# A change to a kernel

A Trainium2 kernel in raw Bass. Each change is traced through the code before it is run; then its result is given, and at the end why.

## The kernel

This version passes the check below. Parts that the changes do not touch are left out, as marked.

~~~python
from contextlib import ExitStack
import numpy as np
import concourse.bass as bass
from concourse import mybir
P = 128
F32 = mybir.dt.float32
F32R = mybir.dt.float32r
ALU = mybir.AluOpType
ACT = mybir.ActivationFunctionType
AX_X = mybir.AxisListType.X
BANK = 512
EPS = 1e-5
# ... lines 13 to 17 left out
    def after(self, instruction, by=1):
        instruction.then_inc(self.sem, by)
        self.value += by
        return self.sem, self.value
def wait(engine, *events):
    for event in events:
        if event is not None:
            engine.wait_ge(*event)
# ... lines 26 to 28 left out
    def sbuf(self, name, shape, dtype=F32):
        return self.stack.enter_context(self.nc.sbuf_tensor(self.prefix + name, shape, dtype))
    def psum(self, name, shape):
        return self.stack.enter_context(self.nc.psum_tensor(self.prefix + name, shape, F32))
    def semaphore(self, name):
        return Counted(self.stack.enter_context(self.nc.semaphore(self.prefix + name)))
def newton_rsqrt(dve, done, out, guess, value, tmp):
    wait(dve, done.after(dve.tensor_tensor(tmp, guess, guess, ALU.mult)))
    wait(dve, done.after(dve.tensor_tensor(tmp, tmp, value, ALU.mult)))
    wait(dve, done.after(dve.tensor_scalar(tmp, tmp, -0.5, 1.5, ALU.mult, ALU.add)))
# ... lines 39 to 41 left out
def mamba_phase(nc, t, x1_dram, bc_dram, mv1, wsum):
    B, L, D = t["x"].shape
    TT = L // 2
    KD = D // P
    DI = t["W_out"].shape[0]
    M = DI // P
    R = t["W_dt"].shape[0]
    N = t["A_log"].shape[1]
    Q = N // 4
    TAPS = t["conv_w"].shape[1]
    DA = 2
    PAIRS = M // 2
    SLOTS = 4 * PAIRS
    assert TT <= P and 2 * L <= BANK and R + 2 * N <= P
    pe, act, dve, pool, sp = nc.tensor, nc.scalar, nc.vector, nc.gpsimd, nc.sync
    with ExitStack() as stack:
        mem = Memory(nc, stack, "a_")
# ... lines 59 to 68 left out
        ident = mem.sbuf("ident", [P, P])
        log_small = mem.sbuf("log_small", [P, 1])
        series_bias = mem.sbuf("series_bias", [P, 1])
        xt = [mem.sbuf(f"xt{i}", [TT, 2, D]) for i in range(3)]
        h = mem.sbuf("h", [TT, 2, D])
        stats = mem.sbuf("stats", [TT, 2, 6])
# ... lines 75 to 81 left out
        hT = mem.sbuf("hT", [P, KD, L])
# ... lines 83 to 95 left out
        S = {n: mem.semaphore(n) for n in (
            "w", "xin0", "xin1", "xin2", "xout0", "xout1", "xout2", "piece0", "piece1", "bcst", "bc0", "bc1", "bc2", "bc3",
            "const", "dve", "act", "pool", "work", "y_ps",
            "dA", "dbx", "u", "scan", "hc", "evac", "xs_done", "zs_done")}
# ... lines 100 to 102 left out
        for dst, src in (
            (w_out[:], t["W_out"].rearrange("(m p) d -> p m d", p=P)),
            (w_x[:], t["W_x"].rearrange("(m p) r -> p m r", p=P)),
            (w_dt[:], t["W_dt"]),
            (a_neg[:], t["A_log"].rearrange("(m p) n -> p m n", p=P)),
            (norm_w[:], t["norm_w"]), (conv_w[:], t["conv_w"].rearrange("(m p) k -> p m k", p=P)),
# ... lines 109 to 115 left out
        S["const"].after(dve.tensor_scalar(a_neg[:], a_neg[:], -1.0, None, ALU.mult))
# ... lines 117 to 123 left out
        for engine in (pe, act, dve, pool):
            wait(engine, weights, consts)
        ev = {}
        def got(*key):
            assert key in ev or min(key[1:]) < 0, key
            return ev.get(key)
        def load_x(b):
            wait(sp, got("x1_stored", b - 3))
            ev["x", b] = S[f"xin{b % 3}"].after(
                sp.dma_start(xt[b % 3][:], t["x"][b].rearrange("(i p) d -> p i d", p=TT)), 16)
        def row_stats(b):
            wait(dve, got("x", b))
            for i in range(2):
                e = S["dve"].after(dve.bn_stats(stats[:, i, :], xt[b % 3][:, i, :]))
            wait(dve, e)
            for i in range(2):
                e = S["dve"].after(dve.bn_aggr(mv[:, i, :], stats[:, i, :]))
            wait(dve, e)
            e = S["dve"].after(dve.tensor_scalar(squares[:, 0, :], mv[:, :, 1], EPS, None, ALU.add))
            wait(dve, e)
            e = S["dve"].after(dve.reciprocal(ntmp[:, 0, :], squares[:, 0, :]))
            wait(dve, e)
            e = S["dve"].after(dve.tensor_tensor(ntmp[:, 1, :], ntmp[:, 0, :], mv[:, :, 1], ALU.mult))
            wait(dve, e)
            ev["squares", b] = S["dve"].after(dve.tensor_scalar(squares[:, 1, :], ntmp[:, 1, :], EPS, None, ALU.add))
# ... lines 149 to 165 left out
                ev["res", b] = S["dve"].after(dve.tensor_scalar(
                    xt[b % 3][:, i, :], xt[b % 3][:, i, :], gain[:, 0, i:i + 1], gain[:, 1, i:i + 1],
                    ALU.mult, ALU.subtract))
        freed = [None] * 6
        turn = [0]
        def next_bank():
            bank = turn[0] % 6
            turn[0] += 1
            wait(pe, freed[bank])
            return bank
        def transpose_h(b):
            wait(pe, got("h", b))
            for half in range(2):
                bank = ev["hT_bank", b, half] = next_bank()
                for k in range(2 * half, 2 * half + 2):
                    for i in range(2):
                        col = (k % 2) * L + i * TT
                        mm = pe.transpose(work[:, bank, col:col + TT], h[:, i, k * P:(k + 1) * P], ident[0:TT, 0:TT])
                ev["hT_ps", b, half] = ev["hT_read", b] = S["work"].after(mm)
        def scale_hT(b):
            for k in range(KD):
                bank = ev["hT_bank", b, k // 2]
                wait(dve, got("hT_ps", b, k // 2), got("part", b - 1, 1))
                ev["hT", b] = freed[bank] = S["dve"].after(dve.tensor_scalar(
                    hT[:, k, :], work[:, bank, (k % 2) * L:(k % 2 + 1) * L], norm_w[:, k:k + 1], None, ALU.mult))
        def project(b, name, pair):
            first = 2 * pair + (M if name == "z_ps" else 0)
            wait(pe, got("hT", b))
# ... lines 194 to 225 left out
        def silus(b):
            wait(act, *(got("conv", b, p) for p in range(PAIRS)), got("z", b), got("dbx_all", b - 2))
# ... lines 228 to 230 left out
        def x_dbl(b):
            wait(pe, got("xs", b))
            bank = ev["xd_bank", b] = next_bank()
            for m in range(M):
                mm = pe.matmul(work[0:R + 2 * N, bank, 0:L], w_x[:, m, :], xs[b % 2][:, m, :],
                               start=(m == 0), stop=(m == M - 1))
            ev["xd_ps", b] = S["work"].after(mm)
        def keep_xd(b):
            bank = ev["xd_bank", b]
            wait(dve, got("xd_ps", b), got("dt_ps", b - 1, PAIRS - 1), got("bc_stored", b - 1))
            ev["xd", b] = freed[bank] = S["dve"].after(dve.tensor_copy(xd[:], work[0:R + 2 * N, bank, 0:L]))
            wait(sp, ev["xd", b])
            ev["bc_stored", b] = S["bcst"].after(sp.dma_start(bc_dram[b], xd[R:R + 2 * N, :]), 16)
        def spread_bc(b, q):
            wait(sp, got("bc_stored", b), got("hc", b * SLOTS + q - 4))
            for dst, row in ((bmat[q], q * Q), (cmat[q], N + q * Q)):
                src = bc_dram[b, row:row + Q, :].partition_broadcast(P)
                ev["bc", b, q] = S[f"bc{q}"].after(sp.dma_start(dst[:], src), 16)
        def dt_raw(b):
            wait(pe, got("xd", b))
            for pair in range(PAIRS):
                bank = ev["dt_bank", b, pair] = next_bank()
                for j in range(2):
                    m = 2 * pair + j
                    mm = pe.matmul(work[:, bank, j * L:(j + 1) * L], w_dt[:, m * P:(m + 1) * P], xd[0:R, :],
                                   start=True, stop=True)
                ev["dt_ps", b, pair] = S["work"].after(mm)
        def softplus_tables(b):
            for pair in range(PAIRS):
                wait(act, got("dt_ps", b, pair), got("xs", b))
                bank = ev["dt_bank", b, pair]
# ... lines 262 to 267 left out
            wait(act, e, got("z_ps", b, PAIRS - 1), got("o_ps", b - 2))
            ev["log", b] = S["act"].after(act.activation(yT[b % 2][:], conv[:], ACT.Ln, bias=1.0))
            square_half(b, 0)
        def square_half(b, half):
            wait(act, got("part", b, 0) if half else None)
            ev["square", b, half] = S["act"].after(act.activation(
                hT[:], conv[:, half * PAIRS:(half + 1) * PAIRS, :], ACT.Square, scale=3.0 ** -0.5, bias=series_bias[:]))
        def softplus_relu(b):
            for pair in range(PAIRS):
                bank = ev["dt_bank", b, pair]
# ... lines 278 to 282 left out
        def softplus_series(b, half):
            tiles = slice(half * PAIRS, (half + 1) * PAIRS)
            wait(dve, ev["square", b, half])
# ... lines 286 to 288 left out
            ev["part", b, half] = S["dve"].after(dve.scalar_tensor_tensor(
                out=dt[b % 2][:, tiles, :], in0=hT[:], scalar=LOG1P_SMALL * (LOG1P_SMALL ** 2 / 3 - LOG1P_SMALL / 2 + 1),
                in1=dt[b % 2][:, tiles, :], op0=ALU.min, op1=ALU.add))
        def softplus_sum(b):
            wait(dve, ev["log", b])
            e = S["dve"].after(dve.tensor_scalar(yT[b % 2][:], yT[b % 2][:], log_small[:], 0.0, ALU.subtract, ALU.max))
            wait(dve, e, ev["part", b, 1])
# ... lines 296 to 325 left out
        def sum_states(g):
            turn_of, q = g // 4, g % 4
            wait(pe, got("hc", g), got("y", turn_of - 2) if q == 0 else None)
            for n in range(Q):
                for j in range(2):
                    mm = pe.matmul(yps[:, turn_of % 2, j * L:(j + 1) * L], ident[:], hs[g % 3][:, j, n, :],
# ... lines 332 to 334 left out
        def add_y(b, pair):
            turn_of = b * PAIRS + pair
            dst = yT[b % 2][:, 2 * pair:2 * pair + 2, :]
# ... lines 338 to 340 left out
        def gate(b):
            wait(pool, got("y", b * PAIRS + PAIRS - 1), got("zs", b))
            ev["gated", b] = S["pool"].after(pool.tensor_tensor(yT[b % 2][:], yT[b % 2][:], zs[b % 2][:], ALU.mult))
        def out_proj(b, i, part):
            wait(pe, got("gated", b))
            bank = ev["o_bank", b, i] = ev["o_bank", b, i] if part else next_bank()
            for m in range(part * PAIRS, (part + 1) * PAIRS):
                mm = pe.matmul(work[0:TT, bank, :], yT[b % 2][:, m, i * TT:(i + 1) * TT], w_out[:, m, :],
                               start=(m == 0), stop=(m == M - 1))
            if part:
                ev["o_ps", b, i] = ev["o_ps", b] = S["work"].after(mm)
        def add_residual(b, i):
            bank = ev["o_bank", b, i]
            wait(dve, got("o_ps", b, i), got("res", b))
# ... lines 355 to 363 left out
            wait(sp, e)
# ... lines 365 to 369 left out
        def load_piece(n):
            wait(sp, got("wsum", n - 2))
# ... lines 372 to 376 left out
        steps = [
            (-24, load_x), (-23, row_stats), (-21, guess_rsqrt), (-21, normalise), (-20, transpose_h), (-19, scale_hT),
            *((p - 18, lambda b, p=p: project(b, "x_ps", p)) for p in range(PAIRS)),
            *((p - 16, lambda b, p=p: last_tap(b, p)) for p in range(PAIRS)),
            *((p - 16, lambda b, p=p: older_taps(b, p)) for p in range(PAIRS)),
            *((p - 14, lambda b, p=p: project(b, "z_ps", p)) for p in range(PAIRS)),
            *((p - 12, lambda b, p=p: keep_z(b, p)) for p in range(PAIRS)),
# ... lines 384 to 387 left out
            (SLOTS + 2, gate),
            *((SLOTS + 4 + 2 * i + part, lambda b, i=i, part=part: out_proj(b, i, part))
              for i in range(2) for part in range(2)),
            *((SLOTS + 6 + 2 * i, lambda b, i=i: add_residual(b, i)) for i in range(2)),
        ]
        for slot in range(-24, B * SLOTS + SLOTS):
            for b in range(B):
                at = slot - b * SLOTS
                if 1 <= at <= SLOTS:
                    sum_states(b * SLOTS + at - 1)
                if 0 <= at < SLOTS:
                    chunk(b, at)
                if 5 <= at <= SLOTS + 1 and at % 4 == 1:
                    add_y(b, (at - 5) // 4)
            for b in range(B):
                for offset, step in steps:
                    if slot - b * SLOTS == offset:
                        step(b)
            if slot >= 0:
                every = B * SLOTS // len(pieces)
                n = slot // every
                if n < len(pieces) and slot % every == 0:
                    load_piece(n)
                if n < len(pieces) and slot % every == every - 1:
                    sum_piece(n)
        for b in range(B - 3, B):
            wait(sp, ev["x1_stored", b])
        nc.all_engine_barrier()
def rstd_of_rows(nc, mem, mv, rstd, done_act, done_dve):
    rows, tiles, _ = mv.shape
    var_eps, guess, tmp = (mem.sbuf(n, [rows, tiles]) for n in ("row_var", "row_guess", "row_tmp"))
    e = done_dve.after(nc.vector.tensor_scalar(var_eps[:], mv[:, :, 1], EPS, None, ALU.add))
    wait(nc.scalar, e)
    wait(nc.scalar, done_act.after(nc.scalar.activation(guess[:], var_eps[:], ACT.Ln)))
    e = done_act.after(nc.scalar.activation(guess[:], guess[:], ACT.Exp, scale=-0.5))
    wait(nc.vector, e)
    return newton_rsqrt(nc.vector, done_dve, rstd[:], guess[:], var_eps[:], tmp[:])
def attention_phase(nc, t, x1_dram, x2_dram, mv1, mv2):
    B, D, KEYS = t["ctxT"].shape
    L = x1_dram.shape[1]
    TT = L // 2
    KD = D // P
    HEADS = 16
    DH = D // HEADS
    GROUP = P // DH
    GROUPS = HEADS // GROUP
    SLOTS = HEADS
    KC = 125
    CHUNKS = KEYS // KC
# ... lines 437 to 443 stand in the diff
    with ExitStack() as stack:
        mem = Memory(nc, stack, "b_")
        wk = [mem.sbuf(f"wk_{n}", [P, KD, D], F32R) for n in ("hi", "lo")]
        wv = [mem.sbuf(f"wv_{n}", [P, KD, D], F32R) for n in ("hi", "lo")]
        wq = mem.sbuf("wq", [P, KD, D])
        wo = mem.sbuf("wo", [P, KD, D])
        bq = mem.sbuf("bq", [P, KD])
        bk = mem.sbuf("bk", [P, KD])
        bv = mem.sbuf("bv", [P, D])
        bo = mem.sbuf("bo", [P, D])
# ... lines 454 to 470 stand in the diff
        rsum = mem.sbuf("rsum", [TT, 2, GROUP])
# ... lines 472 to 486 stand in the diff
            return ev.get(key)
        for dst, src in (
            (wq[:], t["Wq"].rearrange("(k p) n -> p k n", p=P)), (wo[:], t["Wo"].rearrange("(k p) n -> p k n", p=P)),
            (bq[:], t["bq"]), (bk[:], t["bk"]), (ident[:], t["ident"]),
            (bv[:], t["bv"].partition_broadcast(P)), (bo[:], t["bo"].partition_broadcast(P)),
            (mask[:], t["mask"].rearrange("(i p) k -> p i k", p=TT)),
        ):
            weights = S["w"].after(act.dma_start(dst, src), 16)
# ... lines 495 to 504 stand in the diff
        n = 0
# ... lines 506 to 514 stand in the diff
                ev["raw_used", n] = S["ctx_lo"].after(
                    pool.tensor_tensor(w[1][:, k, :], stage[:, 0:D], w[0][:, k, :].bitcast(F32), ALU.subtract))
                n += 1
# ... lines 518 to 529 stand in the diff
            wait(dve, got("x1", b), got("hT_ps", b - 1, 1), rstd_ready)
            for i in range(2):
# ... lines 532 to 729 stand in the diff
def ffn_phase(nc, t, x2_dram, out, mv2, wsum):
    B, L, D = x2_dram.shape
    TT = L // 2
    TILES = 4
    T = TILES * TT
    STEPS = B * L // T
    KD = D // P
    F = t["w1"].shape[0]
    FT = F // P
    LAG = 2
    assert T <= BANK and D <= BANK and wsum.shape[1] == FT + F // D * KD
    pe, act, dve, pool, sp = nc.tensor, nc.scalar, nc.vector, nc.gpsimd, nc.sync
    with ExitStack() as stack:
        mem = Memory(nc, stack, "c_")
        s1 = mem.sbuf("s1", [P, KD, F], F32R)
        s2 = mem.sbuf("s2", [P, FT, D], F32R)
        raw = [mem.sbuf(f"raw{i}", [P, F]) for i in range(2)]
        b1 = mem.sbuf("b1", [P, FT])
        b2 = mem.sbuf("b2", [P, D])
        ident = mem.sbuf("ident", [P, P])
        ones = mem.sbuf("ones", [P, P])
        alpha1 = mem.sbuf("alpha1", [P, FT])
        alpha2 = mem.sbuf("alpha2", [P, KD])
        diag = mem.sbuf("diag", [P, KD, P])
        alpha2_row = mem.sbuf("alpha2_row", [P, D])
        rstd = mem.sbuf("rstd", [TT, 2 * B])
        xt = [mem.sbuf(f"xt{i}", [TT, TILES, D]) for i in range(3)]
        ln = mem.sbuf("ln", [TT, TILES, D])
        hT = [[mem.sbuf(f"hT{i}_{n}", [P, KD, T], F32R) for n in ("hi", "lo")] for i in range(2)]
        g32 = [mem.sbuf(f"g32_{i}", [P, T]) for i in range(2)]
        gT = [[mem.sbuf(f"gT{i}_{n}", [P, T], F32R) for n in ("hi", "lo")] for i in range(LAG + 1)]
        prod = [mem.sbuf(f"prod{i}", [TT, D]) for i in range(2)]
        tps = mem.psum("tps", [P, BANK])
        fps = mem.psum("fps", [P, 3, BANK])
        ops = mem.psum("ops", [P, TILES, BANK])
        S = {n: mem.semaphore(n) for n in (
            "w", "raw0", "raw1", "xin0", "xin1", "xin2", "xout0", "xout1", "xout2", "const", "act", "dve",
            "sign1", "sign2", "pool", "t_ps", "h_hi", "h_lo", "f_ps", "gelu", "g_hi", "g_lo", "o_ps", "prod", "sum")}
        ev = {}
        def got(*key):
            assert key in ev or min(key[1:]) < 0, key
            return ev.get(key)
        for dst, src in ((b1[:], t["b1"]), (ident[:], t["ident"]), (b2[:], t["b2"].partition_broadcast(P))):
            weights = S["w"].after(act.dma_start(dst, src), 16)
        rstd_ready = rstd_of_rows(nc, mem, mv2, rstd, S["act"], S["dve"])
# ... lines 775 to 778 left out
        for n, (src, dst, name) in enumerate(loads):
            stage = raw[n % 2][:] if name == "sign1" else raw[n % 2][:].rearrange("p (c d) -> p c d", d=D)
            wait(sp, got("sign", n - 2))
            e = S[f"raw{n % 2}"].after(sp.dma_start(stage, src), 16)
            wait(act, e)
            ev["sign", n] = S[name].after(act.activation(dst, stage, ACT.Sign))
        signs1, signs2 = ev["sign", KD - 1], ev["sign", 2 * KD - 1]
        for engine in (dve, pe, act, pool):
            wait(engine, weights)
        alpha1_ready = S["const"].after(dve.tensor_scalar(alpha1[:], wsum[:, 0:FT], 1.0 / D, None, ALU.mult))
        e = S["const"].after(dve.tensor_reduce(
            alpha2[:], wsum[:, FT:].rearrange("p (r c) -> p r c", c=F // D), AX_X, ALU.add))
        wait(dve, e)
        for k in range(KD):
            S["const"].after(dve.tensor_scalar(diag[:, k, :], ident[:], alpha2[:, k:k + 1], 1.0 / F, ALU.mult, ALU.mult))
        e = S["const"].after(dve.memset(ones[:], 1.0))
        wait(pe, e)
        for k in range(KD):
            mm = pe.matmul(tps[:, k * P:(k + 1) * P], ones[:], diag[:, k, :], start=True, stop=True)
        e = S["t_ps"].after(mm)
        wait(dve, e)
        alpha2_ready = S["const"].after(dve.tensor_copy(alpha2_row[:], tps[:, 0:D]))
# ... lines 801 to 804 left out
        def load_x2(c):
            wait(sp, got("stored", c - 3))
            ev["x2", c] = S[f"xin{c % 3}"].after(
                sp.dma_start(xt[c % 3][:], x2_tiles[:, TILES * c:TILES * (c + 1), :]), 16)
        def normalise(c):
            wait(dve, got("x2", c), got("h_ps", c - 1, KD - 1), rstd_ready)
            for i in range(TILES):
                n = TILES * c + i
                ev["ln", c] = S["dve"].after(dve.tensor_scalar(
                    ln[:, i, :], xt[c % 3][:, i, :], mv2[:, n, 0:1], rstd[:, n:n + 1], ALU.subtract, ALU.mult))
            wait(pool, ev["ln", c])
            for i in range(TILES):
                ev["res", c] = S["pool"].after(pool.tensor_tensor(
                    xt[c % 3][:, i, :], xt[c % 3][:, i, :], b2[0:TT, :], ALU.add))
        def transpose_h(c, k):
            wait(pe, got("ln", c), got("h_lo", c, k - 1) if k else got("h_lo", c - 1, KD - 1))
            for i in range(TILES):
                mm = pe.transpose(tps[:, i * TT:(i + 1) * TT], ln[:, i, k * P:(k + 1) * P], ident[0:TT, 0:TT])
            ev["h_ps", c, k] = S["t_ps"].after(mm)
            hi, lo = hT[c % 2]
            used = got("f_ps", (c - 2) * FT + FT - 1)
            wait(act, ev["h_ps", c, k], used)
            e = S["h_hi"].after(act.activation(hi[:, k, :], tps[:, 0:T], ACT.Copy))
            wait(dve, e, used)
            ev["h_lo", c, k] = S["h_lo"].after(
                dve.tensor_tensor(lo[:, k, :], tps[:, 0:T], hi[:, k, :].bitcast(F32), ALU.subtract))
        def hidden(n):
            c, f = n // FT, n % FT
            wait(pe, got("h_lo", c, KD - 1), signs1, got("gelu", n - 3))
            for k in range(KD):
                for part in range(2):
                    mm = pe.matmul(fps[:, n % 3, 0:T], s1[:, k, f * P:(f + 1) * P], hT[c % 2][part][:, k, :],
# ... lines 837 to 841 left out
            hi, lo = gT[n % (LAG + 1)]
            wait(dve, ev["gelu", n], got("o_ps", n - LAG - 1))
            e = S["g_hi"].after(dve.tensor_copy(hi[:], g32[n % 2][:]))
            wait(pool, e, got("o_ps", n - LAG - 1))
            ev["g_lo", n] = S["g_lo"].after(pool.tensor_tensor(lo[:], g32[n % 2][:], hi[:].bitcast(F32), ALU.subtract))
        def second(n):
            c, f = n // FT, n % FT
            wait(pe, got("g_lo", n), signs2)
            for i in range(TILES):
                if f == 0:
                    wait(pe, got("prod", c - 1, i))
                for part in range(2):
                    mm = pe.matmul(ops[0:TT, i, :], gT[n % (LAG + 1)][part][:, i * TT:(i + 1) * TT], s2[:, f, :],
# ... lines 855 to 857 left out
            ev["o_ps", n] = S["o_ps"].after(mm) if f < FT - 1 else ev["o_tile", c, TILES - 1]
        def finish(c):
            for i in range(TILES):
# ... lines 861 to 864 left out
                wait(pool, ev["prod", c, i], got("res", c))
                ev["sum", m] = S["sum"].after(
                    pool.tensor_tensor(xt[c % 3][:, i, :], xt[c % 3][:, i, :], prod[m % 2][:], ALU.add))
            wait(sp, ev["sum", m])
            ev["stored", c] = S[f"xout{c % 3}"].after(
                sp.dma_start(out_tiles[:, TILES * c:TILES * (c + 1), :], xt[c % 3][:]), 16)
        steps = [(-12, load_x2), (-8, normalise), *((k - 6, lambda c, k=k: transpose_h(c, k)) for k in range(KD)),
                 (FT + LAG - 1, finish)]
        for slot in range(-12, STEPS * FT + LAG + 1):
# ... lines 874 to 881 left out
        for c in range(STEPS - 3, STEPS):
            wait(sp, ev["stored", c])
def decoder_layer(nc, t, out):
    B, L, D = t["x"].shape
    TT = L // 2
    N = t["A_log"].shape[1]
    F = t["w1"].shape[0]
    x1_dram = nc.dram_tensor("x1_scratch", (B, L, D), F32).ap()
    x2_dram = nc.dram_tensor("x2_scratch", (B, L, D), F32).ap()
    bc_dram = nc.dram_tensor("bc_scratch", (B, 2 * N, L), F32).ap()
    with ExitStack() as stack:
        mem = Memory(nc, stack, "")
        mv1 = mem.sbuf("mv1", [TT, 2 * B, 2])
        mv2 = mem.sbuf("mv2", [TT, 2 * B, 2])
# ... lines 896 to 921 left out
~~~

## The check

Each version is built for the chip and then run in the instruction-level simulator with its race detector on. The run must end, and the outputs must be finite and agree with the reference within bounds. A version can fail by a data race, a semaphore race, a deadlock, NaN or inf, wrong values, a read of memory that it has not written, or a refusal by the build. The simulator fills memory that was never written with NaN and refuses most reads of bytes that still belong to an earlier tile.

## Change 1, to the kernel above

~~~diff
--- before.py
+++ after.py
@@ -437,7 +437,9 @@
     HALF = KEYS // 2
     HPAD = HALF + HALF % 2
     KPAD = 2 * HPAD
+    PAIRS = CHUNKS // 2
     RING = GROUP + 1
+    RAWS = 4
     SCALE = float(DH) ** -0.5
     assert KC * CHUNKS == KEYS and CHUNKS % 2 == 0 and 2 * L <= BANK and HPAD <= BANK
     pe, act, dve, pool, sp = nc.tensor, nc.scalar, nc.vector, nc.gpsimd, nc.sync
@@ -454,17 +456,17 @@
         ident = mem.sbuf("ident", [P, P])
         mask = mem.sbuf("mask", [TT, 2, KEYS])
         rstd = mem.sbuf("rstd", [TT, 2 * B])
-        raw = [mem.sbuf(f"raw{i}", [P, KPAD]) for i in range(2)]
+        raw = [mem.sbuf(f"raw{i}", [P, KPAD]) for i in range(RAWS)]
         ctx = [mem.sbuf(f"ctx_{n}", [P, KD, KPAD], F32R) for n in ("hi", "lo")]
-        k32 = mem.sbuf("k32", [P, HPAD])
-        kT = [[mem.sbuf(f"kT{i}_{n}", [P, KPAD], F32R) for n in ("hi", "lo")] for i in range(2)]
+        k32 = [mem.sbuf(f"k32_{i}", [P, KPAD]) for i in range(2)]
+        q32 = [mem.sbuf(f"q32_{i}", [P, L]) for i in range(2)]
+        k_stack = [mem.sbuf(f"k_stack{j}", [P, KPAD], F32R) for j in range(GROUP)]
+        q_stack = [mem.sbuf(f"q_stack{j}", [P, L], F32R) for j in range(GROUP)]
         v = [mem.sbuf(f"v{i}", [KC, CHUNKS, D]) for i in range(2)]
         xt = [mem.sbuf(f"xt{i}", [TT, 2, D]) for i in range(2)]
         ln = mem.sbuf("ln", [TT, 2, D])
         stats = mem.sbuf("stats", [TT, 2, 6])
         hT = mem.sbuf("hT", [P, KD, L])
-        q32 = mem.sbuf("q32", [P, L])
-        qz = [[mem.sbuf(f"qz{i}_{n}", [P, GROUP, L], F32R) for n in ("hi", "lo")] for i in range(2)]
         sc = [mem.sbuf(f"sc{i}", [TT, 2, KEYS]) for i in range(2)]
         nmax = mem.sbuf("nmax", [TT, 2, HEADS])
         esum = mem.sbuf("esum", [TT, 2, HEADS])
@@ -472,15 +474,14 @@
         rwide = mem.sbuf("rwide", [TT, 2, GROUP, DH])
         pT = [mem.sbuf(f"pT{i}", [KC, CHUNKS, L]) for i in range(RING)]
         rb = mem.sbuf("rb", [P, L])
-        oT = mem.sbuf("oT", [P, GROUPS, L])
+        oT = [mem.sbuf(f"oT{i}", [P, GROUPS, L]) for i in range(2)]
         sps = mem.psum("sps", [P, 4, BANK])
         tps = mem.psum("tps", [P, 2, BANK])
-        vps = mem.psum("vps", [P, BANK])
-        ups = mem.psum("ups", [P, BANK])
+        ups = mem.psum("ups", [P, 2, BANK])
         S = {n: mem.semaphore(n) for n in (
-            "w", "raw0", "raw1", "xin0", "xin1", "xout0", "xout1", "const", "act", "dve", "pool",
-            "unit", "s_ps", "ttr", "exp", "t_ps", "pt_act", "pt_dve", "pv", "ctx_hi", "ctx_lo", "k_hi", "k_lo",
-            "q_hi", "q_lo", "free_act", "free_dve")}
+            "w", *(f"raw{i}" for i in range(RAWS)), "xin0", "xin1", "xout0", "xout1", "const", "act", "dve", "pool",
+            "unit", "s_ps", "ttr", "exp", "t_ps", "pt_act", "pt_dve", "pv", "ctx_hi", "ctx_lo", "k_hi", "k_again",
+            "k_lo", "q_hi", "q_lo", "free_act", "free_dve")}
         ev = {}
         def got(*key):
             assert key in ev or min(key[1:]) < 0, key
@@ -495,10 +496,8 @@
         wait(dve, weights)
         S["const"].after(dve.tensor_scalar(bq[:], bq[:], SCALE, None, ALU.mult))
         S["const"].after(dve.tensor_scalar(mask[:], mask[:], NEG_INF_SCALE, None, ALU.mult))
-        for i in range(2):
-            for part in qz[i]:
-                S["const"].after(dve.memset(part[:].bitcast(F32), 0.0))
-            consts = S["const"].after(dve.memset(raw[i][:], 0.0))
+        for tile in (*raw, *k_stack, *q_stack):
+            consts = S["const"].after(dve.memset(tile[:].bitcast(F32), 0.0))
         for engine in (pe, act, dve, pool, sp):
             wait(engine, weights, consts)
         rstd_ready = rstd_of_rows(nc, mem, mv1, rstd, S["act"], S["dve"])
@@ -506,9 +505,9 @@
         for w, name in ((wk, "Wk"), (wv, "Wv")):
             src = t[name].rearrange("(k p) n -> p k n", p=P)
             for k in range(KD):
-                stage = raw[n % 2]
-                wait(sp, got("raw_used", n - 2))
-                e = S[f"raw{n % 2}"].after(sp.dma_start(stage[:, 0:D], src[:, k, :]), 16)
+                stage = raw[n % RAWS]
+                wait(sp, got("raw_used", n - RAWS))
+                e = S[f"raw{n % RAWS}"].after(sp.dma_start(stage[:, 0:D], src[:, k, :]), 16)
                 wait(dve, e)
                 e = S["ctx_hi"].after(dve.tensor_copy(w[0][:, k, :], stage[:, 0:D]))
                 wait(pool, e)
@@ -518,12 +517,11 @@
         split_weights = ev["raw_used", n - 1]
         wait(pe, split_weights)
         wait(dve, split_weights)
-        for i in range(2):
-            consts = S["const"].after(dve.memset(raw[i][:], 0.0))
-        wait(sp, consts)
+        wait(sp, split_weights)
         TERMS = ((0, 0), (0, 1), (1, 0))
+        pool_last = [split_weights]
         def load_x1(b):
-            wait(sp, got("x2_stored", b - 2))
+            wait(sp, got("x2_stored", b - 2), got("x2_read", b - 2))
             ev["x1", b] = S[f"xin{b % 2}"].after(
                 sp.dma_start(xt[b % 2][:], x1_dram[b].rearrange("(i p) d -> p i d", p=TT)), 16)
         def normalise(b):
@@ -532,198 +530,249 @@
                 ev["ln", b] = S["dve"].after(dve.tensor_scalar(
                     ln[:, i, :], xt[b % 2][:, i, :], mv1[:, 2 * b + i, 0:1], rstd[:, 2 * b + i:2 * b + i + 1],
                     ALU.subtract, ALU.mult))
-            wait(pool, ev["ln", b])
-            for i in range(2):
-                ev["res", b] = S["pool"].after(pool.tensor_tensor(xt[b % 2][:, i, :], xt[b % 2][:, i, :], bo[0:TT, :], ALU.add))
-        last_free = [None]
-        def unit_begins():
-            wait(pe, last_free[0])
+            wait(pool, ev["ln", b], pool_last[0])
+            for i in range(2):
+                pool_last[0] = ev["res", b] = S["pool"].after(pool.tensor_tensor(xt[b % 2][:, i, :], xt[b % 2][:, i, :], bo[0:TT, :], ALU.add))
+        units = [0]
+        freed = [None, None]
+        def next_bank():
+            bank = units[0] % 2
+            units[0] += 1
+            wait(pe, freed[bank])
+            return bank
         def transpose_h(b, part):
-            unit_begins()
+            bank = next_bank()
             wait(pe, got("ln", b))
             for k2 in range(2):
                 for i in range(2):
-                    mm = pe.transpose(ups[:, k2 * L + i * TT:k2 * L + (i + 1) * TT],
+                    mm = pe.transpose(ups[:, bank, k2 * L + i * TT:k2 * L + (i + 1) * TT],
                                       ln[:, i, (2 * part + k2) * P:(2 * part + k2 + 1) * P], ident[0:TT, 0:TT])
             ev["hT_ps", b, part] = S["unit"].after(mm)
             wait(act, ev["hT_ps", b, part], got("q_ps", b - 1, GROUPS - 1))
-            ev["hT", b] = last_free[0] = S["free_act"].after(act.activation(
-                hT[:, 2 * part:2 * part + 2, :], ups[:, 0:2 * L].rearrange("p (k l) -> p k l", k=2), ACT.Copy))
-        def load_ctx(b):
-            for k in range(KD):
-                n = b * KD + k
-                wait(sp, got("ctx_lo", n - 2))
-                ev["raw", n] = S[f"raw{n % 2}"].after(
-                    sp.dma_start(raw[n % 2][:, 0:KEYS], t["ctxT"][b].rearrange("(k p) s -> p k s", p=P)[:, k, :]), 16)
-                wait(dve, ev["raw", n], got("k_ps", b - 1, GROUPS - 1, 1))
-                ev["ctx_hi", n] = S["ctx_hi"].after(dve.tensor_copy(ctx[0][:, k, :], raw[n % 2][:]))
-                wait(pool, ev["ctx_hi", n], got("k_ps", b - 1, GROUPS - 1, 1))
-                ev["ctx_lo", n] = ev["ctx", b] = S["ctx_lo"].after(pool.tensor_tensor(
-                    ctx[1][:, k, :], raw[n % 2][:], ctx[0][:, k, :].bitcast(F32), ALU.subtract))
+            ev["hT", b] = freed[bank] = S["free_act"].after(act.activation(
+                hT[:, 2 * part:2 * part + 2, :], ups[:, bank, 0:2 * L].rearrange("p (k l) -> p k l", k=2), ACT.Copy))
+        def load_ctx(b, k):
+            n = b * KD + k
+            wait(sp, got("ctx_lo", n - RAWS))
+            ev["raw", n] = S[f"raw{n % RAWS}"].after(
+                sp.dma_start(raw[n % RAWS][:, 0:KEYS], t["ctxT"][b].rearrange("(k p) s -> p k s", p=P)[:, k, :]), 16)
+        def split_ctx(b, k):
+            n = b * KD + k
+            stage = raw[n % RAWS]
+            used = (got("k_ps", b - 1, GROUPS - 1, 1), got("v_ps", b - 1, CHUNKS - 1))
+            wait(dve, ev["raw", n], *used)
+            ev["ctx_hi", n] = S["ctx_hi"].after(dve.tensor_copy(ctx[0][:, k, :], stage[:]))
+            wait(pool, ev["ctx_hi", n], *used, pool_last[0])
+            pool_last[0] = ev["ctx_lo", n] = ev["ctx", b] = S["ctx_lo"].after(pool.tensor_tensor(
+                ctx[1][:, k, :], stage[:], ctx[0][:, k, :].bitcast(F32), ALU.subtract))
         def project_k(b, g, half):
             G = b * GROUPS + g
-            unit_begins()
+            bank = next_bank()
             wait(pe, got("ctx", b))
             cols = slice(half * HPAD, (half + 1) * HPAD)
             for n, (i, j) in enumerate(TERMS):
                 for k in range(KD):
-                    mm = pe.matmul(ups[:, 0:HPAD], wk[i][:, k, g * P:(g + 1) * P], ctx[j][:, k, cols],
+                    mm = pe.matmul(ups[:, bank, 0:HPAD], wk[i][:, k, g * P:(g + 1) * P], ctx[j][:, k, cols],
                                    start=(n == 0 and k == 0), stop=(n == 2 and k == KD - 1))
             ev["k_ps", b, g, half] = S["unit"].after(mm)
-            wait(act, ev["k_ps", b, g, half], got("k_lo", 2 * G + half - 1))
-            e = last_free[0] = S["free_act"].after(act.activation(
-                k32[:], ups[:, 0:HPAD], ACT.Identity, bias=bk[:, g:g + 1]))
-            hi, lo = kT[G % 2]
-            wait(dve, e, got("s_ps", 4 * (G - 1) - 1))
-            e = S["k_hi"].after(dve.tensor_copy(hi[:, cols], k32[:]))
-            wait(pool, e, got("s_ps", 4 * (G - 1) - 1))
-            ev["k_lo", 2 * G + half] = S["k_lo"].after(
-                pool.tensor_tensor(lo[:, cols], k32[:], hi[:, cols].bitcast(F32), ALU.subtract))
+            used = GROUP * (G - 1) - 1
+            wait(act, ev["k_ps", b, g, half], got("k_lo", used), got("k_hi", used), got("k_again", used))
+            ev["k32", G] = freed[bank] = S["free_act"].after(act.activation(
+                k32[G % 2][:, cols], ups[:, bank, 0:HPAD], ACT.Identity, bias=bk[:, g:g + 1]))
         def project_v(b, c):
-            unit_begins()
+            bank = next_bank()
             wait(pe, got("ctx", b))
             for n, (i, j) in enumerate(TERMS):
                 for k in range(KD):
-                    mm = pe.matmul(ups[0:KC, :], ctx[i][:, k, c * KC:(c + 1) * KC], wv[j][:, k, :],
+                    mm = pe.matmul(ups[0:KC, bank, :], ctx[i][:, k, c * KC:(c + 1) * KC], wv[j][:, k, :],
                                    start=(n == 0 and k == 0), stop=(n == 2 and k == KD - 1))
-            e = S["unit"].after(mm)
-            wait(dve, e, got("pv", b - 2, GROUPS - 1))
-            ev["v", b] = last_free[0] = S["free_dve"].after(
-                dve.tensor_tensor(v[b % 2][:, c, :], ups[0:KC, :], bv[0:KC, :], ALU.add))
+            ev["v_ps", b, c] = S["unit"].after(mm)
+            wait(dve, ev["v_ps", b, c], got("pv", b - 2, GROUPS - 1))
+            ev["v", b] = freed[bank] = S["free_dve"].after(
+                dve.tensor_tensor(v[b % 2][:, c, :], ups[0:KC, bank, :], bv[0:KC, :], ALU.add))
         def project_q(b, g):
             G = b * GROUPS + g
-            unit_begins()
+            bank = next_bank()
             wait(pe, got("hT", b))
             for k in range(KD):
-                mm = pe.matmul(ups[:, 0:L], wq[:, k, g * P:(g + 1) * P], hT[:, k, :], start=(k == 0), stop=(k == KD - 1))
+                mm = pe.matmul(ups[:, bank, 0:L], wq[:, k, g * P:(g + 1) * P], hT[:, k, :],
+                               start=(k == 0), stop=(k == KD - 1))
             ev["q_ps", b, g] = S["unit"].after(mm)
-            wait(act, ev["q_ps", b, g], got("q_lo", G - 1))
-            e = last_free[0] = S["free_act"].after(act.activation(
-                q32[:], ups[:, 0:L], ACT.Identity, bias=bq[:, g:g + 1], scale=SCALE))
-            hi, lo = qz[G % 2]
-            wait(dve, e, got("s_ps", 4 * (G - 1) - 1))
-            for j in range(GROUP):
-                rows = slice(j * DH, (j + 1) * DH)
-                e = S["q_hi"].after(dve.tensor_copy(hi[rows, j, :], q32[rows, :]))
-            wait(dve, e)
-            for j in range(GROUP):
-                rows = slice(j * DH, (j + 1) * DH)
-                ev["q_lo", G] = S["q_lo"].after(dve.tensor_tensor(
-                    lo[rows, j, :], q32[rows, :], hi[rows, j, :].bitcast(F32), ALU.subtract))
+            used = GROUP * (G - 1) - 1
+            wait(act, ev["q_ps", b, g], got("q_lo", used), got("q_hi", used))
+            ev["q32", G] = freed[bank] = S["free_act"].after(act.activation(
+                q32[G % 2][:], ups[:, bank, 0:L], ACT.Identity, bias=bq[:, g:g + 1], scale=SCALE))
+        def quadrant(n, turn):
+            start = (n + turn) % GROUP * DH
+            return slice(start, start + DH)
+        def stack_head(n):
+            G = n // GROUP
+            ks, qs, k, q = k_stack[n % GROUP], q_stack[n % GROUP], k32[G % 2], q32[G % 2]
+            rows = quadrant(n, 0)
+            used = got("s_ps", n - GROUP)
+            wait(dve, ev["k32", G], used)
+            e = ev["k_hi", n] = S["k_hi"].after(dve.tensor_copy(ks[rows, :], k[rows, :]))
+            wait(pool, e, used, pool_last[0])
+            pool_last[0] = ev["k_lo", n] = S["k_lo"].after(pool.tensor_tensor(
+                ks[quadrant(n, 1), :], k[rows, :], ks[rows, :].bitcast(F32), ALU.subtract))
+            wait(dve, ev["q32", G])
+            e = S["q_hi"].after(dve.tensor_copy(qs[rows, :], q[rows, :]))
+            ev["q_hi", n] = S["q_hi"].after(dve.tensor_copy(qs[quadrant(n, 1), :], q[rows, :]))
+            wait(dve, e)
+            ev["q_lo", n] = S["q_lo"].after(dve.tensor_tensor(
+                qs[quadrant(n, 2), :], q[rows, :], qs[rows, :].bitcast(F32), ALU.subtract))
+        def stack_k_again(n):
+            G = n // GROUP
+            wait(act, ev["k32", G], got("s_ps", n - GROUP))
+            ev["k_again", n] = S["k_again"].after(act.activation(
+                k_stack[n % GROUP][quadrant(n, 2), :], k32[G % 2][quadrant(n, 0), :], ACT.Copy))
         def scores(n):
-            G, j = n // GROUP, n % GROUP
-            wait(pe, got("k_lo", 2 * G + 1), got("q_lo", G))
+            wait(pe, got("k_hi", n), got("k_lo", n), got("k_again", n), got("q_hi", n), got("q_lo", n))
             for i in range(2):
                 wait(pe, got("ttr", n - 1, i))
                 for half in range(2):
-                    for m, (a, c) in enumerate(TERMS):
-                        mm = pe.matmul(sps[0:TT, 2 * i + half, 0:HPAD], qz[G % 2][a][:, j, i * TT:(i + 1) * TT],
-                                       kT[G % 2][c][:, half * HALF:half * HALF + HPAD], start=(m == 0), stop=(m == 2))
+                    mm = pe.matmul(sps[0:TT, 2 * i + half, 0:HPAD], q_stack[n % GROUP][:, i * TT:(i + 1) * TT],
+                                   k_stack[n % GROUP][:, half * HALF:half * HALF + HPAD], start=True, stop=True)
                 ev["s_ps", n, i] = ev["s_ps", n] = S["s_ps"].after(mm)
-        def softmax(n):
+        def negate_and_mask(n):
             h = n % HEADS
             for i in range(2):
-                wait(dve, got("s_ps", n, i), got("t_ps", n - 2))
+                wait(dve, got("s_ps", n, i), got("t_ps", n - 2, PAIRS - 1))
                 ev["ttr", n, i] = S["ttr"].after(dve.tensor_tensor_reduce(
                     out=sc[n % 2][:, i, :].rearrange("p (a k) -> p a k", a=2), in0=sps[0:TT, 2 * i:2 * i + 2, 0:HALF],
                     in1=mask[:, i, :].rearrange("p (a k) -> p a k", a=2), scale=-1.0, scalar=3.0e38,
                     op0=ALU.add, op1=ALU.min, accum_out=nmax[:, i, h:h + 1]))
+        def exponentials(n):
+            h = n % HEADS
             for i in range(2):
                 wait(act, ev["ttr", n, i], got("rsum", n // GROUP - GROUPS))
                 ev["exp", n] = S["exp"].after(act.activation(
                     sc[n % 2][:, i, :], sc[n % 2][:, i, :], ACT.Exp, scale=-1.0, bias=nmax[:, i, h:h + 1],
                     accum_out=esum[:, i, h:h + 1]))
-        def transpose_p(n):
-            wait(pe, got("exp", n))
-            for pair in range(CHUNKS // 2):
-                bank = (n * (CHUNKS // 2) + pair) % 2
-                wait(pe, got("t_free", n * (CHUNKS // 2) + pair - 2))
-                for c2 in range(2):
-                    c = 2 * pair + c2
-                    for i in range(2):
-                        mm = pe.transpose(tps[0:KC, bank, c2 * L + i * TT:c2 * L + (i + 1) * TT],
-                                          sc[n % 2][:, i, c * KC:(c + 1) * KC], ident[0:TT, 0:TT])
-                e = ev["t_ps", n] = S["t_ps"].after(mm)
-                dst = pT[n % RING][:, 2 * pair:2 * pair + 2, :]
-                src = tps[0:KC, bank, 0:2 * L].rearrange("p (c l) -> p c l", c=2)
-                G = (n - RING) // GROUP
-                freed = got("pv", G // GROUPS, G % GROUPS) if n >= RING else None
-                if bank == 0:
-                    wait(act, e, freed)
-                    ev["t_free", n * (CHUNKS // 2) + pair] = ev["pT_act", n] = S["pt_act"].after(
-                        act.activation(dst, src, ACT.Copy))
-                else:
-                    wait(dve, e, freed)
-                    ev["t_free", n * (CHUNKS // 2) + pair] = ev["pT_dve", n] = S["pt_dve"].after(
-                        dve.tensor_copy(dst, src))
-        def weigh_v(b, g):
+        def transpose_p(n, pair, engine):
+            tile = n * PAIRS + pair
+            bank = tile % 2
+            wait(pe, got("exp", n), got("t_free", tile - 2))
+            for c2 in range(2):
+                c = 2 * pair + c2
+                for i in range(2):
+                    mm = pe.transpose(tps[0:KC, bank, c2 * L + i * TT:c2 * L + (i + 1) * TT],
+                                      sc[n % 2][:, i, c * KC:(c + 1) * KC], ident[0:TT, 0:TT])
+            e = ev["t_ps", n, pair] = S["t_ps"].after(mm)
+            dst = pT[n % RING][:, 2 * pair:2 * pair + 2, :]
+            src = tps[0:KC, bank, 0:2 * L].rearrange("p (c l) -> p c l", c=2)
+            G = (n - RING) // GROUP
+            wait(engine, e, got("pv", G // GROUPS, G % GROUPS) if n >= RING else None)
+            if engine is act:
+                ev["t_free", tile] = ev["pT_act", n] = S["pt_act"].after(act.activation(dst, src, ACT.Copy))
+            else:
+                ev["t_free", tile] = ev["pT_dve", n] = S["pt_dve"].after(dve.tensor_copy(dst, src))
+        def invert_sums(b, g):
             G = b * GROUPS + g
-            first = G * GROUP
-            wait(dve, got("exp", first + GROUP - 1), got("r_ps", G - 1))
-            e = S["dve"].after(dve.reciprocal(rsum[:], esum[:, :, g * GROUP:(g + 1) * GROUP]))
-            ev["rsum", G] = e
-            wait(dve, e)
-            for i in range(2):
-                e = S["dve"].after(dve.tensor_copy(rwide[:, i], rsum[:, i, :].unsqueeze(2).broadcast_to([TT, GROUP, DH])))
-            wait(pe, got("pT_act", first + GROUP - 1), got("pT_dve", first + GROUP - 1), got("v", b), got("oT", G - 1))
-            for c in range(CHUNKS):
-                for j in range(GROUP):
-                    n = first + j
-                    mm = pe.matmul(vps[j * DH:(j + 1) * DH, 0:L], v[b % 2][:, c, (g * GROUP + j) * DH:(g * GROUP + j + 1) * DH],
-                                   pT[n % RING][:, c, :], start=(c == 0), stop=(c == CHUNKS - 1))
-            ev["pv", b, g] = S["pv"].after(mm)
-            unit_begins()
-            wait(pe, e)
-            for i in range(2):
-                mm = pe.matmul(ups[:, i * TT:(i + 1) * TT], rwide[:, i].rearrange("p j d -> p (j d)"),
+            wait(dve, got("exp", G * GROUP + GROUP - 1), got("r_ps", G - 1))
+            e = ev["rsum", G] = S["dve"].after(dve.reciprocal(rsum[:], esum[:, :, g * GROUP:(g + 1) * GROUP]))
+            wait(dve, e)
+            for i in range(2):
+                ev["rwide", G] = S["dve"].after(
+                    dve.tensor_copy(rwide[:, i], rsum[:, i, :].unsqueeze(2).broadcast_to([TT, GROUP, DH])))
+        def spread_sums(b, g):
+            G = b * GROUPS + g
+            bank = next_bank()
+            wait(pe, got("rwide", G))
+            for i in range(2):
+                mm = pe.matmul(ups[:, bank, i * TT:(i + 1) * TT], rwide[:, i].rearrange("p j d -> p (j d)"),
                                ident[0:TT, 0:TT], start=True, stop=True)
             ev["r_ps", G] = S["unit"].after(mm)
             wait(act, ev["r_ps", G], got("oT", G - 1))
-            ev["rb", G] = last_free[0] = S["free_act"].after(act.activation(rb[:], ups[:, 0:L], ACT.Copy))
+            ev["rb", G] = freed[bank] = S["free_act"].after(act.activation(rb[:], ups[:, bank, 0:L], ACT.Copy))
+        def weigh_v(b, g):
+            G = b * GROUPS + g
+            last = G * GROUP + GROUP - 1
+            bank = ev["pv_bank", G] = next_bank()
+            wait(pe, got("pT_act", last), got("pT_dve", last), got("v", b))
+            for c in range(CHUNKS):
+                for j in range(GROUP):
+                    mm = pe.matmul(ups[j * DH:(j + 1) * DH, bank, 0:L],
+                                   v[b % 2][:, c, (g * GROUP + j) * DH:(g * GROUP + j + 1) * DH],
+                                   pT[(G * GROUP + j) % RING][:, c, :], start=(c == 0), stop=(c == CHUNKS - 1))
+            ev["pv", b, g] = S["pv"].after(mm)
         def scale_o(b, g):
             G = b * GROUPS + g
-            wait(dve, got("pv", b, g), got("rb", G), got("o_ps", b - 1))
-            ev["oT", G] = S["dve"].after(dve.tensor_tensor(oT[:, g, :], vps[:, 0:L], rb[:], ALU.mult))
+            bank = ev["pv_bank", G]
+            wait(dve, got("pv", b, g), got("rb", G), got("o_ps", b - 2))
+            ev["oT", G] = freed[bank] = S["free_dve"].after(
+                dve.tensor_tensor(oT[b % 2][:, g, :], ups[:, bank, 0:L], rb[:], ALU.mult))
         def out_proj(b, i):
-            unit_begins()
+            bank = next_bank()
             wait(pe, got("oT", b * GROUPS + GROUPS - 1))
             for g in range(GROUPS):
-                mm = pe.matmul(ups[0:TT, :], oT[:, g, i * TT:(i + 1) * TT], wo[:, g, :],
+                mm = pe.matmul(ups[0:TT, bank, :], oT[b % 2][:, g, i * TT:(i + 1) * TT], wo[:, g, :],
                                start=(g == 0), stop=(g == GROUPS - 1))
             ev["o_ps", b] = S["unit"].after(mm)
             wait(dve, ev["o_ps", b], got("res", b))
-            e = last_free[0] = S["free_dve"].after(
-                dve.tensor_tensor(xt[b % 2][:, i, :], xt[b % 2][:, i, :], ups[0:TT, :], ALU.add))
-            wait(dve, e)
-            e = S["dve"].after(dve.bn_stats(stats[:, i, :], xt[b % 2][:, i, :]))
-            wait(dve, e)
-            e = S["dve"].after(dve.bn_aggr(mv2[:, 2 * b + i, :], stats[:, i, :]))
-            if i == 1:
-                wait(sp, e)
-                ev["x2_stored", b] = S[f"xout{b % 2}"].after(
-                    sp.dma_start(x2_dram[b].rearrange("(i p) d -> p i d", p=TT), xt[b % 2][:]), 16)
-        steps = [
-            (-9, load_x1), (-7, normalise), (-6, load_ctx),
-            (-5, lambda b: transpose_h(b, 0)), (-4, lambda b: transpose_h(b, 1)),
-            *((4 * g - 4 + half, lambda b, g=g, half=half: project_k(b, g, half))
-              for g in range(GROUPS) for half in range(2)),
-            *((4 * g - 2, lambda b, g=g: project_q(b, g)) for g in range(GROUPS)),
-            (-3, lambda b: project_v(b, 0)), (-2, lambda b: project_v(b, 1)), (-2, lambda b: project_v(b, 2)),
-            (-1, lambda b: project_v(b, 3)), (-1, lambda b: project_v(b, 4)), (0, lambda b: project_v(b, 5)),
+            ev["x2", b, i] = freed[bank] = S["free_dve"].after(
+                dve.tensor_tensor(xt[b % 2][:, i, :], xt[b % 2][:, i, :], ups[0:TT, bank, :], ALU.add))
+        def row_stats(b):
+            wait(dve, ev["x2", b, 1])
+            for i in range(2):
+                e = S["dve"].after(dve.bn_stats(stats[:, i, :], xt[b % 2][:, i, :]))
+            ev["x2_read", b] = e
+            wait(dve, e)
+            for i in range(2):
+                S["dve"].after(dve.bn_aggr(mv2[:, 2 * b + i, :], stats[:, i, :]))
+            wait(sp, ev["x2", b, 1])
+            ev["x2_stored", b] = S[f"xout{b % 2}"].after(
+                sp.dma_start(x2_dram[b].rearrange("(i p) d -> p i d", p=TT), xt[b % 2][:]), 16)
+        early = [
+            (-13, lambda b: load_ctx(b, 0)), (-13, lambda b: load_ctx(b, 1)),
+            (-12, lambda b: load_ctx(b, 2)), (-12, lambda b: load_ctx(b, 3)),
+            (-8, lambda b: split_ctx(b, 0)), (-8, lambda b: split_ctx(b, 1)),
+            (-7, lambda b: split_ctx(b, 2)), (-7, lambda b: split_ctx(b, 3)),
+            (-8, load_x1), (-6, normalise),
+            *((4 * g + 6, lambda b, g=g: scale_o(b, g)) for g in range(GROUPS)),
+            *((4 * g + 5, lambda b, g=g: invert_sums(b, g)) for g in range(GROUPS)),
+            (SLOTS + 8, row_stats),
+        ]
+        first = [
+            *((4 * g - 6, lambda b, g=g: project_k(b, g, 0)) for g in range(GROUPS)),
+            *((4 * g - 5, lambda b, g=g: project_k(b, g, 1)) for g in range(GROUPS)),
+            *((4 * g - 4, lambda b, g=g: project_q(b, g)) for g in range(GROUPS)),
             *((4 * g + 5, lambda b, g=g: weigh_v(b, g)) for g in range(GROUPS)),
-            *((4 * g + 6, lambda b, g=g: scale_o(b, g)) for g in range(GROUPS)),
-            (SLOTS + 3, lambda b: out_proj(b, 0)), (SLOTS + 4, lambda b: out_proj(b, 1)),
         ]
-        for slot in range(-9, B * SLOTS + 5):
-            if 0 <= slot < B * SLOTS:
-                scores(slot)
-                softmax(slot)
+        second = [
+            (-5, lambda b: transpose_h(b, 0)), (-5, lambda b: transpose_h(b, 1)),
+            *((slot, lambda b, c=c: project_v(b, c)) for c, slot in enumerate((-4, -2, -1, 0, 2, 3))),
+            *((4 * g + 5, lambda b, g=g: spread_sums(b, g)) for g in range(GROUPS)),
+            (SLOTS + 4, lambda b: out_proj(b, 0)), (SLOTS + 7, lambda b: out_proj(b, 1)),
+        ]
+        def issue(steps, slot):
             for b in range(B):
                 for offset, step in steps:
                     if slot - b * SLOTS == offset:
                         step(b)
-            if 1 <= slot <= B * SLOTS:
-                transpose_p(slot - 1)
+        for slot in range(-13, B * SLOTS + 9):
+            now = 0 <= slot < B * SLOTS
+            before = 1 <= slot <= B * SLOTS
+            if now:
+                scores(slot)
+            issue(early[-5:-1], slot)
+            if now:
+                negate_and_mask(slot)
+            issue([e for e in early if e not in early[-5:-1]], slot)
+            if before:
+                transpose_p(slot - 1, 0, act)
+            if now:
+                exponentials(slot)
+            if 0 <= slot + 2 < B * SLOTS:
+                stack_head(slot + 2)
+            issue(first, slot)
+            if before:
+                transpose_p(slot - 1, 1, dve)
+            if 0 <= slot + 2 < B * SLOTS:
+                stack_k_again(slot + 2)
+            issue(second, slot)
+            if before:
+                transpose_p(slot - 1, 2, act)
         for b in range(B - 2, B):
             wait(sp, ev["x2_stored", b])
         nc.all_engine_barrier()
~~~

### Trace

1. Hunks in order.
- Constants: PAIRS, RAWS = 4.
- Tiles: `raw` four deep, `k32`/`q32` double and full width. `k_stack`, `q_stack` replace `kT`, `qz`. `oT` is double, and `vps` folds into two-bank `ups`.
- Semaphores: raw0..3, `k_again` added.
- Memsets: now over raw, k_stack, q_stack. The second raw memset goes, `wait(sp, split_weights)` comes.
- Weight staging modulo 4.
- `pool_last` chain on Pool; `next_bank` with `freed` replaces `unit_begins`.
- `load_ctx`/`split_ctx` separated; `project_*`, `stack_head`, `stack_k_again`, one-matmul `scores`, split softmax, per-pair `transpose_p`, `invert_sums`/`spread_sums`/`weigh_v`, `row_stats`, a new slot schedule.

2. Shapes. `project_v` has six slots and `transpose_p` three pairs, so CHUNKS = 6, KEYS = 750, HALF = 375, HPAD = 376, KPAD = 752. D = 512 with DH = 32, GROUP = 4, GROUPS = 4 fits the printed tiles. PSUM: sps 4 + tps 2 + ups 2 = 8 banks, exactly full as before.

3. SBUF. Changes: raw +6016 bytes, k32 +4512, kT to k_stack 0, q32 +4L, qz 64L to 16L, oT +16L. Net is 10528 − 28L, about +4.9 KB at L = 200. At that L the fixed tiles and the 196L bytes of L-scaled tiles come to about 203,400 bytes, against about 208 KiB. L is not printed; at 256 the sum would be about 214,300. The mamba phase holds far more L-wide tiles, which argues for L near 200 or less. The space fits unless L is near its limit.

4. Is the stacked product right? For head n, k quadrants n, n+1, n+2 (mod 4) hold hi, lo, hi; q quadrants hold hi, hi, lo. The sum is k_hi·q_hi + k_lo·q_hi + k_hi·q_lo, the former TERMS. Stack n%4 always uses the same quadrants, so the fourth stays at the memset zero. Columns 375..750 for half 1 stay inside 752, and `sps[..., 0:HALF]` drops the pad column.

5. Pad bytes: `split_ctx` reads `stage[:]`, 752 wide. DMAs write 0:512 or 0:750, so 750:752 keep the first memset, which sp awaits through `wait(engine, weights, consts)`. The removed second memset is not needed. The first ctx loads follow the weights by `wait(sp, split_weights)`.

6. Operand legality. `ks[quadrant(n, 1), :], k[rows, :], ks[rows, :]`: both inputs start in one quadrant. The same holds for q_lo, so the VectorE two-quadrant hang in the Trainium skill is not met. Outputs shift to another quadrant on DVE, ACT and Pool; the Trainium skill states no bar on that, but for Pool it is the least tried operand here. The GPSIMD page warns that consecutive Pool instructions do not order the cores; each shifted write is bracketed by `pool_last[0]`. The two adds in `normalise` are disjoint, and the later wait takes the second's count.

7. Buffer reuse, k32 and q32: `project_k` for G waits k_lo, k_hi, k_again of 4(G−1)−1, the last head of G−2, the previous owner of slot G%2. For G = 2 that is head 3, emitted at slot 1, while project_k(2,0) comes at slot 2. Last reader covered. q32 waits q_lo and q_hi of the same head; good.

8. Stacks: `stack_head(n)` at slot n−2 waits `s_ps` n−4, emitted at slot n−4. DVE and Pool wait `used`, ACT waits it in `stack_k_again`. `scores(n)` waits all five producers. The second q_hi is stored as the event, and counts are cumulative, so the first is covered.

9. Can a two-bank rotation overwrite an unread bank? `weigh_v` sets no `freed`; `scale_o` does, one slot later. The danger is two further `next_bank` calls in between. weigh_v runs at slots ≡ 1 mod 4 (5, 9, 13, 17). In `first`, project_k sits at ≡ 2 and 3, project_q at 0. In `second`, transpose_h is at −5 ≡ 3, project_v at 0, 2, 3, 0, 2, 3, out_proj at 20 ≡ 0 and 23 ≡ 3. Only spread_sums shares the slot, taking the other bank. At 4g+6 `scale_o` is in the early list, before any bank claim. Since SLOTS = 16, other batches have the same residues. No stale `freed`.

10. `early[-5:-1]`: the last nine entries are four scale_o, four invert_sums, row_stats; the slice is exactly the invert_sums. scale_o and row_stats stay in the second issue.

11. Do the `got` keys exist when asked? load_x1(b) at 16b−8 asks x2_stored b−2; row_stats(b−2) is at 16(b−2)+24 = 16b−8, same slot, but `for b in range(B)` reaches b−2 first. split_ctx at 16b−8 asks k_ps(b−1,3,1) at 16b−9. weigh_v(b,0) at 5 asks v, finished at 3, and pT of head 4G+3 at slot 4G+4. transpose_p(5) at slot 6 asks pv group 0, emitted at slot 5; transpose_p(8) at slot 9 comes before weigh_v(1) but asks only group 0. project_v(b) asks pv(b−2,3), long past. out_proj at 20 asks oT from slot 18. Every wait names an earlier emission, so no cycle can form.

12. Semaphores: each has one incrementing engine or one DMA ring. raw0..3 are reloaded only after ctx_lo (or raw_used) n−4, which follows the DVE wait on that load. xout: load_x1 has waited the prior store on sp.

13. Softmax and tps: tile = 3n+pair, bank tile%2, PE waits `t_free` tile−2. ACT drains pairs 0 and 2, DVE pair 1, each under its own event. sc is rewritten after t_ps(n−2, 2). nmax reuse is covered by exp through that same event. rsum/rwide wait r_ps G−1; rb waits oT G−1.

14. Removed wait: formerly sp waited on `bn_aggr`; now the last pair is awaited by nobody before `nc.all_engine_barrier()`, and the next phase's DVE `tensor_scalar` reads mv2. By the VectorE page the automatic DRAIN does not make a same-engine read-after-write safe. Earlier batches are covered by later `dve` waits such as that in invert_sums; the last at slot 16B+8 is not. What remains is the barrier. The loop notes describe all-engine barriers as drain plus wait on every engine, and a drain waits for the engine to go idle, which closes this if the raw call does the same; its body is not printed. This is the weakest point.

15. DVE write-after-read on `stats` across batches lies 16 slots apart, with later `dve` waits between. The store and bn_stats only read xt together; load_x1 waits both.

16. Weighing: no certain fault. The riskiest new access is the final mv2 read, resting on `nc.all_engine_barrier()`; next are the quadrant-shifted Pool write, closed by `wait(pool, e, used, pool_last[0])`, and the unknown L for space. The forecast is a pass.

Verdict before the run: it passes the check (chance of passing: 75 in 100).

### Result

The version passed the check.

## Why change 1 passed

A near version failed with a data race:

~~~text
RaceCondition: Single-core race (core 0)
WRITE(b_raw0) without proper synchronization with prior op READ(b_raw0) which is Pool instruction #298, but this WRITE is only synchronized with Pool instructions through #297. The current op is SDMA packets on HWDGE queue of SP (qSPDynamicHW) engines 0,1,2,3,4,5,6,7,8,9,10,11,12,13,14,15 (#220 on engine 0).
Prior Instruction I-13948 :  PL TensorTensor wait:S[b_ctx_hi]>=5 out=[dt.float32r@b_wv_lo_set:[[2048, 128], [1, 512]]] in=[dt.float32@b_raw0_set:[[752, 128], [1, 512]], dt.float32@b_wv_hi_set:[[2048, 128], [1, 512]]] op=AluOpType.subtract  update:S[b_ctx_lo]++1
[cut]
~~~

From that version to this one (the hunks that bear on the fault; 5 others are left out):

~~~diff
--- before.py
+++ after.py
@@ -518,9 +518,9 @@
         wait(pe, split_weights)
         wait(dve, split_weights)
-        for tile in raw:
-            consts = S["const"].after(dve.memset(tile[:, KEYS:KPAD], 0.0))
+        wait(sp, split_weights)
         TERMS = ((0, 0), (0, 1), (1, 0))
+        pool_last = [split_weights]
         def load_x1(b):
-            wait(sp, got("x2_stored", b - 2))
+            wait(sp, got("x2_stored", b - 2), got("x2_read", b - 2))
             ev["x1", b] = S[f"xin{b % 2}"].after(
                 sp.dma_start(xt[b % 2][:], x1_dram[b].rearrange("(i p) d -> p i d", p=TT)), 16)
~~~

The easiest place to break was the hand-over of the four `raw` tiles from weight staging to context loads. Pool reads `stage[:, 0:D]` last, in the subtract that increments `ctx_lo`; the sync queue then overwrites the same tile in `load_ctx`. For batch 0 the wait `got("ctx_lo", n - RAWS)` has a negative index and yields nothing, so that function alone orders nothing. `wait(sp, split_weights)` does: `split_weights` is `ev["raw_used", n - 1]`, the count of the last weight subtract, and all those subtracts raise one Pool semaphore.

The near version lacked that line. Its message names a write of `b_raw0`, synchronized with Pool only through #297, against Pool #298, which writes `b_wv_lo` and reads `b_raw0`. With RAWS = 4 and KD = 4 that is staging load 4, the first of `wv` (its wait `b_ctx_hi>=5` agrees). The sync queue had waited only up to load 3's subtract, through `got("raw_used", n - RAWS)` at load 7. The rule, from the message: a DMA write must be synchronized with the prior Pool reader, here by a wait of sp that reaches it. The near version's pad memsets ran on DVE, and nothing there made sp wait.

The same diff's `pool_last` and `x2_read` lines concern other pairs that this message does not show.

On a chip. No chip run of this version is shown, and a pass in the simulator leaves that open.

The trace in hindsight. The forecast was right. Step 5 decided it, citing `wait(sp, split_weights)`; step 12 repeats that reuse briefly.

Step 9's "Only spread_sums shares the slot" holds for the slot of `weigh_v`, residue 1, which is the slot it speaks of.

Step 11 is loose in "transpose_p(8) at slot 9 comes before weigh_v(1)": that is true of pair 0 alone, since pairs 1 and 2 are issued after `issue(first, slot)`. All three ask only group 0, so its conclusion stands.

Step 12's "reloaded only after ctx_lo (or raw_used) n−4" holds as an order, but it does not name the wait for batch 0's context loads: there `got("ctx_lo", n - RAWS)` is None, and `wait(sp, split_weights)` orders them.

Step 3 rested on an unprinted L, and step 14 on an unprinted barrier body; the pass settles both for the check only.

To carry over. When a staging ring changes depth and is reused by a second loop whose first reuse waits have negative indices, check that the loading queue itself waits for the last reader of the earlier loop.
